# A change to a kernel

A Trainium2 kernel in Tile. Each change is traced through the code before it is run; then its result is given, and at the end why.

## The inputs

From the reference program:

~~~python
kernel_name = 'mk_conv_attn_hybrid_d2_conv_nhwc96_b0d37e'
~~~

The reference program's inputs, by name, type and shape:

~~~text
x: float32 [4, 64, 64, 96]
L0_conv_ln_gamma: float32 [96]
L0_conv_ln_beta: float32 [96]
L0_conv_W_in: float32 [96, 4896]
L0_conv_b_in: float32 [4896]
L0_conv_W_out: float32 [96, 96]
L0_conv_b_out: float32 [96]
L1_attn_Wqkv: float32 [96, 288]
L1_attn_bqkv: float32 [288]
L1_attn_Wff: float32 [96, 96]
L1_attn_bff: float32 [96]
L1_ffn_W1: float32 [384, 96]
L1_ffn_b1: float32 [384]
L1_ffn_W2: float32 [96, 384]
L1_ffn_b2: float32 [96]
~~~

## The kernel

This version passes the check below.

~~~python
from contextlib import ExitStack
import concourse.bass as bass
import concourse.tile as tile
from concourse import mybir
from concourse.masks import make_identity
from concourse._compat import with_exitstack
F32 = mybir.dt.float32
F32R = mybir.dt.float32r
F16 = mybir.dt.float16
F8 = mybir.dt.float8e5
AF = mybir.ActivationFunctionType
ALU = mybir.AluOpType
AX = mybir.AxisListType
P = 128
B, H, W, C = 4, 64, 64, 96
L = H * W
S = 16
CA = C + 1
J = 4
TC = P * J
NCH = L // TC
N = B * NCH
NCG = C // 32
NSH = S // 4
NT = NCG * NSH
G = 32
GR = C // G
HEADS = 6
D = C // HEADS
HID = 4 * C
NK = HID // P
A0, B0, C0 = 3 * C, 3 * C + C * S, 3 * C + 2 * C * S
FRONT = -22
GN0, GN_EVERY = 22, 6
FFN0 = 15
XBUFS = 2 * NCH + 5
DRAIN_EVERY = 2
@with_exitstack
def conv_attn_hybrid_kernel(
    ctx: ExitStack,
    tc: tile.TileContext,
    x: bass.AP,
    ln_gamma: bass.AP,
    ln_beta: bass.AP,
    w_in: bass.AP,
    b_in: bass.AP,
    w_out: bass.AP,
    b_out: bass.AP,
    wqkv: bass.AP,
    bqkv: bass.AP,
    wff: bass.AP,
    bff: bass.AP,
    w1: bass.AP,
    b1: bass.AP,
    w2: bass.AP,
    b2: bass.AP,
    out: bass.AP,
):
    nc = tc.nc
    PSUM = bass.MemoryType.PSUM
    ctx.enter_context(tc.manual_schedule())
    const = ctx.enter_context(tc.tile_pool(name="const", bufs=1))
    big = ctx.enter_context(tc.tile_pool(name="big", bufs=2))
    work = ctx.enter_context(tc.tile_pool(name="work", bufs=2))
    small = ctx.enter_context(tc.tile_pool(name="small", bufs=4))
    psum = ctx.enter_context(tc.tile_pool(name="psum", bufs=1, space=PSUM))
    BANKS = {"A": 2, "B": 1, "C": 1, "Y": 1, "M": 2, "G": 1}
    def bank(tag, shape, name):
        return psum.tile(shape, F32, tag=tag, name=name, bufs=BANKS[tag])
    x_v = x.rearrange("b h w c -> b (h w c)").rearrange(
        "b (i j p c) -> b i p j c", i=NCH, p=P, j=J
    )
    out_v = out.rearrange("b h w c -> b (h w c)").rearrange(
        "b (i j p c) -> b i p j c", i=NCH, p=P, j=J
    )
    xt = {}
    def load_x(b, i):
        t = big.tile([P, J, C], F32, tag="x", name=f"x_{b}_{i}", bufs=XBUFS)
        nc.sync.dma_start(t, x_v[b, i])
        xt[b, i] = t
    for i in range(NCH):
        load_x(0, i)
    gam = const.tile([C, 1], F32, name="gam")
    nc.scalar.dma_start(gam, ln_gamma.unsqueeze(1))
    bet = const.tile([C, 1], F32, name="bet")
    nc.scalar.dma_start(bet, ln_beta.unsqueeze(1))
    raw0 = big.tile([C, A0], F32, tag="x", name="raw0", bufs=XBUFS)
    nc.scalar.dma_start(raw0, w_in[:, 0:A0])
    raws, brows = {}, {}
    for k, c0 in enumerate((B0, A0, C0)):
        for cg in range(NCG):
            t = big.tile([C, 32 * S], F32, tag="xat", name=f"raw{k}{cg}", bufs=NCH + 2)
            n0 = c0 + cg * 32 * S
            nc.scalar.dma_start(t, w_in[:, n0 : n0 + 32 * S])
            raws[k, cg] = t
        brows[k] = work.tile([NCG, 32 * S], F32, tag="ch", name=f"brow{k}", bufs=6)
        nc.scalar.dma_start(
            brows[k], b_in[c0 : c0 + C * S].rearrange("(g n) -> g n", g=NCG)
        )
    b_dug = const.tile([C, 3], F32, name="b_dug")
    for k in range(3):
        nc.scalar.dma_start(b_dug[:, k : k + 1], b_in[k * C : (k + 1) * C].unsqueeze(1))
    ident = const.tile([P, P], F32, name="ident")
    make_identity(nc, ident)
    ones = const.tile([P, P], F32, name="ones")
    nc.gpsimd.memset(ones, 1.0)
    def blocks(name, heads, width, value):
        t = const.tile([C, heads, width], F32, name=name)
        nc.gpsimd.memset(t, value)
        nc.gpsimd.affine_select(
            out=t, in_=t, compare_op=ALU.is_ge, fill=0.0, base=0,
            pattern=[[-width, heads], [0, width]], channel_multiplier=1,
        )
        nc.gpsimd.affine_select(
            out=t, in_=t, compare_op=ALU.is_ge, fill=0.0, base=width - 1,
            pattern=[[width, heads], [0, width]], channel_multiplier=-1,
        )
        return t.rearrange("p h d -> p (h d)")
    third = blocks("third", G, GR, 1.0 / GR)
    mhalf = const.tile([P, J], F32, name="mhalf")
    nc.gpsimd.memset(mhalf, -0.5)
    def split_high(dst, src):
        nc.scalar.copy(dst[0:C, 0], src)
    def split_low(dst, src, engine):
        engine.tensor_tensor(dst[0:C, 1], src, dst[0:C, 0].bitcast(F32), ALU.subtract)
    def split_copies(dst):
        v = dst.bitcast(F32)
        nc.sync.dma_start(v[C:P, 0], v[64:C, 0])
        nc.sync.dma_start(v[C:P, 1], v[64:C, 1])
        nc.sync.dma_start(v[0:64, 2], v[0:64, 0])
        nc.sync.dma_start(v[64:P, 2], v[0:64, 1])
    def split_rows(xs, xl, lo):
        nc.sync.dma_start(xl[0:64, :].bitcast(F32), lo[0:64, :].bitcast(F32))
        nc.sync.dma_start(xl[64:P, :].bitcast(F32), lo[0:64, :].bitcast(F32))
        nc.sync.dma_start(xs[C:P, :].bitcast(F32), lo[64:C, :].bitcast(F32))
    def project(ps, wt, split):
        xs, xl = split
        for n, mv in enumerate((xs, xs, xl)):
            nc.tensor.matmul(ps, lhsT=wt[:, n], rhs=mv, start=(n == 0), stop=(n == 2))
    bets = const.tile([P, 2], F32R, name="bets")
    betl = const.tile([P, 2], F32R, name="betl")
    betlo = const.tile([C, 2], F32R, name="betlo")
    nc.scalar.copy(bets[0:C, :], bet.to_broadcast([C, 2]))
    nc.gpsimd.tensor_tensor(
        betlo, bet.to_broadcast([C, 2]), bets[0:C, :].bitcast(F32), ALU.subtract
    )
    split_rows(bets, betl, betlo)
    w_dug = const.tile([P, 3, 3 * C], F32R, name="w_dug")
    split_high(w_dug, raw0)
    split_low(w_dug, raw0, nc.gpsimd)
    split_copies(w_dug)
    w_bac = [const.tile([P, 3, NCG, NSH * P], F32R, name=f"w_{k}") for k in range(3)]
    b_bac = const.tile([P, 3, NCG, NSH], F32, name="b_bac")
    def cols(k, cg):
        return (
            w_bac[k][:, :, cg].rearrange("k n (s c) -> k n s c", s=S),
            raws[k, cg].rearrange("k (c s) -> k s c", s=S),
        )
    def high(k):
        for cg in range(NCG):
            split_high(*cols(k, cg))
    def low(k, engine):
        for cg in range(NCG):
            split_low(*cols(k, cg), engine)
        split_copies(w_bac[k].rearrange("k n g c -> k n (g c)"))
    def bias_dug():
        ps = bank("Y", [C, 3, 2], "dug_ps")
        for k in range(3):
            project(ps[:, k], w_dug[:, :, k * C : (k + 1) * C], (bets, betl))
        nc.vector.tensor_tensor(b_dug, b_dug, ps[:, :, 0], ALU.add)
    betd = []
    for nm, t in (("s", bets), ("l", betl)):
        m = const.tile([P, NCG, 4], F32R, name=f"betd_{nm}")
        nc.gpsimd.memset(m.bitcast(F32), 0.0)
        for cg in range(NCG):
            nc.gpsimd.tensor_copy(m[:, cg, cg : cg + 1], t[:, 0:1].bitcast(F32))
        betd.append(m)
    def bias(k):
        ps = bank("Y", [4, NSH * P], f"bias_ps{k}")
        for cg in range(NCG):
            for n, t in enumerate((betd[0], betd[0], betd[1])):
                nc.tensor.matmul(
                    ps, lhsT=t[:, cg, :], rhs=w_bac[k][:, n, cg],
                    start=(cg == 0 and n == 0), stop=(cg == NCG - 1 and n == 2),
                )
        row = work.tile([NCG, NSH * P], F32, tag="ch", name=f"bias{k}", bufs=6)
        nc.vector.tensor_tensor(
            row.rearrange("g (s c) -> g s c", s=S),
            ps[0:NCG].rearrange("g (s c) -> g s c", s=S),
            brows[k].rearrange("g (c s) -> g s c", s=S), ALU.add,
        )
        t_ps = bank("C", [P, NSH, NCG], f"biast_ps{k}")
        for sh in range(NSH):
            nc.tensor.transpose(
                t_ps[:, sh, :], row[:, sh * P : (sh + 1) * P], ident[:NCG, :NCG]
            )
        nc.vector.tensor_copy(b_bac[:, k], t_ps.rearrange("p h g -> p g h"))
    w_o = const.tile([CA, C], F32, name="w_o")
    nc.scalar.dma_start(w_o[0:C, :], w_out)
    nc.scalar.dma_start(w_o[C:CA, :], b_out.unsqueeze(0))
    w_qkv = const.tile([CA, 3 * C], F32, name="w_qkv")
    nc.scalar.dma_start(w_qkv[0:C, :], wqkv)
    nc.scalar.dma_start(w_qkv[C:CA, :], bqkv.unsqueeze(0))
    w_ff = const.tile([C, C], F32, name="w_ff")
    nc.scalar.dma_start(w_ff, wff)
    w_qt = const.tile([CA, CA], F32, name="w_qt")
    kvff = const.tile([CA, C], F32, name="kvff")
    nc.scalar.dma_start(kvff[C:CA, :], bff.unsqueeze(0))
    w1_q = const.tile([C, HID], F8, name="w1_q")
    w2_q = const.tile([P, NK, C], F8, name="w2_q")
    b1_q = const.tile([P, NK], F32, name="b1_q")
    b2_q = const.tile([P, C], F32, name="b2_q")
    w1_sb = big.tile([P, NK, C], F32, tag="x", name="w1_sb", bufs=XBUFS)
    nc.scalar.dma_start(w1_sb, w1.rearrange("(m p) k -> p m k", p=P))
    w2_sb = big.tile([C, HID], F32, tag="x", name="w2_sb", bufs=XBUFS)
    nc.scalar.dma_start(w2_sb, w2)
    b1_sb = big.tile([NK, P], F32, tag="x", name="b1_sb", bufs=XBUFS)
    nc.scalar.dma_start(b1_sb, b1.rearrange("(m p) -> m p", p=P))
    b2_sb = big.tile([P, C], F32, tag="x", name="b2_sb", bufs=XBUFS)
    nc.scalar.dma_start(b2_sb, b2.partition_broadcast(P))
    def weights_attention():
        nc.gpsimd.memset(w_qt[C:CA, :], 0.0)
        nc.gpsimd.memset(w_qt[C:CA, C:CA], 1.0)
        ps = bank("Y", [C, CA], "wq_ps")
        nc.tensor.transpose(ps, w_qkv[:, 0:C], ident[:CA, :CA])
        nc.vector.tensor_copy(w_qt[0:C, :], ps)
    def weights_ffn1():
        ps = bank("Y", [C, HID], "w1_ps")
        for m in range(NK):
            nc.tensor.transpose(ps[:, m * P : (m + 1) * P], w1_sb[:, m, :], ident)
        nc.vector.tensor_copy(w1_q, ps, saturate=False)
    def weights_ffn2():
        ps = bank("Y", [P, NK, C], "w2_ps")
        for m in range(NK):
            nc.tensor.transpose(ps[:, m, :], w2_sb[:, m * P : (m + 1) * P], ident[:C, :C])
        nc.vector.tensor_copy(w2_q, ps, saturate=False)
    def weights_bias():
        ps = bank("Y", [P, NK], "b1_ps")
        nc.tensor.transpose(ps, b1_sb, ident[:NK, :NK])
        b1_8 = small.tile([P, NK], F8, tag="b1_8", name="b1_8", bufs=1)
        nc.vector.tensor_copy(b1_8, ps, saturate=False)
        nc.vector.tensor_copy(b1_q, b1_8)
        b2_8 = small.tile([P, C], F8, tag="b2_8", name="b2_8", bufs=1)
        nc.vector.tensor_copy(b2_8, b2_sb, saturate=False)
        nc.vector.tensor_copy(b2_q, b2_8)
    yg = const.tile([CA, TC], F32, name="yg")
    nc.gpsimd.memset(yg[C:CA, :], 1.0)
    xa_t = []
    for r in range(2):
        t = const.tile([P, J, CA], F32, tag=f"xa{r}", name=f"xa{r}")
        nc.gpsimd.memset(t[:, :, C:CA], 1.0)
        xa_t.append(t)
    fold = const.tile([P, 32], F32, name="fold")
    hmask = []
    def late_constants():
        nc.gpsimd.tensor_tensor(fold, ident[:, 0:32], ident[:, 32:64], ALU.add)
        nc.gpsimd.tensor_tensor(fold, fold, ident[:, 64:96], ALU.add)
        nc.gpsimd.tensor_tensor(fold, fold, ident[:, 96:128], ALU.add)
        hmask.append(blocks("hmask", HEADS, D, D ** -0.5))
    gram_ps = bank("G", [CA, CA], "gram")
    nc.vector.memset(gram_ps, 0.0)
    def rsqrt(dst, var, eps):
        nc.gpsimd.tensor_scalar(dst, var, eps, None, ALU.add)
        nc.gpsimd.tensor_tensor(dst, dst, mhalf[:, : dst.shape[1]], ALU.pow)
    class LayerNorm:
        def __init__(self, eps, nm):
            self.eps, self.nm = eps, nm
        def stats(self, src):
            st = small.tile([P, J, 6], F32, tag="st", name=f"st_{self.nm}")
            self.mv = small.tile([P, J, 2], F32, tag="mv", name=f"mv_{self.nm}")
            for j in range(J):
                nc.vector.bn_stats(st[:, j, :], src[:, j, :])
            for j in range(J):
                nc.vector.bn_aggr(self.mv[:, j, :], st[:, j, :])
        def rstd(self):
            self.r = small.tile([P, J], F32, tag="rstd", name=f"rstd_{self.nm}")
            rsqrt(self.r, self.mv[:, :, 1], self.eps)
        def apply(self, dst, src):
            nmr = small.tile([P, J], F32, tag="nmr", name=f"nmr_{self.nm}")
            nc.vector.scalar_tensor_tensor(
                nmr, self.mv[:, :, 0], -1.0, self.r, ALU.mult, ALU.mult
            )
            for j in range(J):
                nc.scalar.activation(
                    dst[:, j, 0:C], src[:, j, :], AF.Identity,
                    bias=nmr[:, j : j + 1], scale=self.r[:, j : j + 1],
                )
        def apply_vector(self, dst, src):
            for j in range(J):
                nc.vector.tensor_scalar(
                    dst[:, j, 0:C], src[:, j, :], self.mv[:, j, 0:1], self.r[:, j : j + 1],
                    ALU.subtract, ALU.mult,
                )
    gn = {}
    def flat(t):
        return t.rearrange("p j c -> p (j c)")
    steps = {}
    def at(step, fn, *args):
        steps.setdefault(step, []).append((fn, args))
    class GroupNorm:
        def __init__(self, b):
            self.b = b
            self.mv = small.tile([C, 2], F32, tag="gmv", name=f"gmv_{b}", bufs=2)
        def transpose(self, n, tag):
            self.ps = bank(tag, [C, TC], f"gx_ps_{self.b}_{n}")
            for j in range(J):
                nc.tensor.transpose(
                    self.ps[:, j * P : (j + 1) * P], xt[self.b, n][:, j, :], ident
                )
        def stats(self, n):
            if n == 0:
                self.st = small.tile([C, NCH, 6], F32, tag="gst", name="gst_0", bufs=1)
            nc.vector.bn_stats(self.st[:, n, :], self.ps)
        def aggregate(self):
            nc.vector.bn_aggr(self.mv, self.st)
        def first(self):
            self.transpose(0, "B")
            t = small.tile([C, 1], F32, tag="gc", name=f"gc_{self.b}", bufs=2)
            nc.scalar.activation(self.ps, self.ps, AF.Copy, accum_out=t)
            self.c = small.tile([C, 1], F32, tag="gmc", name=f"gmc_{self.b}", bufs=2)
            nc.scalar.activation(self.c, t, AF.Copy, scale=-1.0 / TC)
            self.s = small.tile([C, 2, NCH], F32, tag="gsq", name=f"gsq_{self.b}", bufs=2)
        def sums(self, n):
            self.transpose(n, "B")
            for k, fn in enumerate((AF.Identity, AF.Square)):
                nc.scalar.activation(
                    self.ps, self.ps, fn, bias=self.c if k == 0 else 0.0,
                    accum_out=self.s[:, k, n : n + 1],
                )
        def moments(self):
            t = small.tile([C, 2], F32, tag="gt", name=f"gt_{self.b}", bufs=2)
            nc.vector.tensor_reduce(t, self.s, AX.X, ALU.add)
            nc.vector.tensor_scalar_mul(t, t, 1.0 / L)
            nc.vector.tensor_tensor(self.mv[:, 0:1], t[:, 0:1], self.c, ALU.subtract)
            nc.vector.tensor_tensor(t[:, 0:1], t[:, 0:1], t[:, 0:1], ALU.mult)
            nc.vector.tensor_tensor(self.mv[:, 1:2], t[:, 1:2], t[:, 0:1], ALU.subtract)
        def mean(self):
            ps = bank("M", [C, 2], f"gm_ps_{self.b}")
            nc.tensor.matmul(ps[:, 0:1], lhsT=third, rhs=self.mv[:, 0:1], start=True, stop=True)
            self.m = small.tile([C, 2], F32, tag="gm", name=f"gm_{self.b}", bufs=2)
            nc.vector.tensor_copy(self.m[:, 0:1], ps[:, 0:1])
            w = small.tile([C, 1], F32, tag="gw", name=f"gw_{self.b}", bufs=2)
            nc.vector.tensor_tensor(w, self.mv[:, 0:1], self.m[:, 0:1], ALU.subtract)
            nc.vector.scalar_tensor_tensor(
                w, w, w, self.mv[:, 1:2], ALU.mult, ALU.add
            )
            self.w = w
        def root(self):
            ps = bank("M", [C, 2], f"gv_ps_{self.b}")
            nc.tensor.matmul(ps[:, 0:1], lhsT=third, rhs=self.w, start=True, stop=True)
            v = small.tile([C, 1], F32, tag="gv", name=f"gv_{self.b}", bufs=2)
            nc.vector.tensor_scalar(v, ps[:, 0:1], 1e-5, None, ALU.add)
            nc.gpsimd.tensor_tensor(self.m[:, 1:2], v, mhalf[0:C, 0:1], ALU.pow)
        def diagonal(self):
            self.dg = small.tile([C, 2, C], F32, tag="gdg", name=f"gdg_{self.b}", bufs=1)
            for k in range(2):
                nc.scalar.activation(
                    self.dg[:, k, :], ident[0:C, 0:C], AF.Copy, scale=self.m[:, k : k + 1]
                )
        def spread(self):
            ps = bank("M", [P, 2, C], f"gmr_ps_{self.b}")
            nc.tensor.matmul(
                ps.rearrange("p k c -> p (k c)"), lhsT=ones[0:C, :],
                rhs=self.dg.rearrange("p k c -> p (k c)"), start=True, stop=True,
            )
            t = small.tile([P, 2, C], F32, tag="gmr", name=f"gmr_{self.b}", bufs=2)
            nc.scalar.copy(t, ps)
            gn[self.b] = [t[:, k, :].unsqueeze(1).to_broadcast([P, J, C]) for k in range(2)]
    def gn_first():
        q = GroupNorm(0)
        for n in range(NCH):
            q.transpose(n, "AM"[n % 2])
            q.stats(n)
        q.aggregate()
        q.mean()
        q.root()
        q.diagonal()
        q.spread()
    def group_norm(b, s0):
        q = {}
        def make():
            q["g"] = GroupNorm(b)
            q["g"].first()
        def call(name, *args):
            getattr(q["g"], name)(*args)
        at(s0 + GN0 - 6, make)
        for n in range(NCH):
            at(s0 + GN0 + GN_EVERY * n - 8, load_x, b, n)
            at(s0 + GN0 + GN_EVERY * n, call, "sums", n)
        e = s0 + GN0 + GN_EVERY * (NCH - 1) + 1
        for n, name in enumerate(("moments", "mean", "root", "diagonal", "spread")):
            at(e + n, call, name)
    split, rep, gate = {}, {}, {}
    def front(b, i, s0):
        nm = f"{b}_{i}"
        v, ln = {}, LayerNorm(1e-3, f"c_{nm}")
        def centre():
            v["t"] = big.tile([P, J, C], F32, tag="z", name=f"z_{nm}")
            nc.gpsimd.tensor_tensor(v["t"], xt[b, i], gn[b][0], ALU.subtract)
        def scale():
            nc.gpsimd.tensor_tensor(v["t"], v["t"], gn[b][1], ALU.mult)
        def transpose():
            v["ps"] = bank("M", [C, TC], f"xnt_ps_{nm}")
            for j in range(J):
                nc.tensor.transpose(v["ps"][:, j * P : (j + 1) * P], v["t"][:, j, :], ident)
        def high():
            v["xs"] = work.tile([P, TC], F32R, tag="xs", name=f"xs_{nm}")
            nc.scalar.activation(v["xs"][0:C, :], v["ps"], AF.Copy, scale=gam)
        def low():
            lo = work.tile([C, TC], F32R, tag="lo", name=f"lo_{nm}", bufs=1)
            v["xl"] = work.tile([P, TC], F32R, tag="xl", name=f"xl_{nm}")
            nc.vector.scalar_tensor_tensor(
                lo, v["ps"], gam, v["xs"][0:C, :].bitcast(F32), ALU.mult, ALU.subtract
            )
            split_rows(v["xs"], v["xl"], lo)
            split[b, i] = v["xs"], v["xl"]
        def copies(tag, src):
            for cg in range(NCG):
                t = work.tile([P, TC], F32, tag=tag, name=f"{tag}_{nm}_{cg}", bufs=5)
                for q in range(4):
                    nc.sync.dma_start(t[q * 32 : (q + 1) * 32, :], src[cg * 32 : (cg + 1) * 32, :])
                rep[tag, b, i, cg] = t
        def proj(k):
            ps = v["ps"] = bank("M", [C, TC], f"dug{k}_ps_{nm}")
            project(ps, w_dug[:, :, k * C : (k + 1) * C], split[b, i])
        def d_out():
            v["d"] = work.tile([C, TC], F32, tag="d", name=f"d_{nm}", bufs=1)
            nc.scalar.activation(v["d"], v["ps"], AF.Identity, bias=b_dug[:, 2:3])
            copies("d4", v["d"])
        def du_out():
            du = work.tile([C, TC], F32, tag="du", name=f"du_{nm}", bufs=1)
            nc.vector.scalar_tensor_tensor(
                du, v["ps"], b_dug[:, 0:1], v["d"], ALU.add, ALU.mult
            )
            copies("du4", du)
        def gate_out():
            gate[b, i] = work.tile([C, TC], F32, tag="gate", name=f"gate_{nm}")
            nc.scalar.activation(gate[b, i], v["ps"], AF.Sigmoid, bias=b_dug[:, 1:2])
        s = s0 + FRONT
        at(s, centre)
        at(s + 1, scale)
        at(s + 5, lambda: ln.stats(v["t"]))
        at(s + 6, ln.rstd)
        at(s + 7, lambda: ln.apply(v["t"], v["t"]))
        at(s + 10, transpose)
        at(s + 11, high)
        at(s + 11, low)
        at(s + 14, proj, 2)
        at(s + 15, d_out)
        at(s + 15, proj, 0)
        at(s + 16, du_out)
        at(s + 16, proj, 1)
        at(s + 17, gate_out)
    state = {}
    class Tile:
        def __init__(self, k):
            self.g, r = divmod(k, NT)
            self.sh, self.cg = divmod(r, NCG)
            self.b, self.i = divmod(self.g, NCH)
            self.nm = f"{self.b}_{self.i}_{self.sh}_{self.cg}"
            self.cols = slice(self.sh * P, (self.sh + 1) * P)
        def proj(self, tag, wt):
            ps = bank(tag, [P, TC], f"{tag}ps_{self.nm}")
            project(ps, wt[:, :, self.cg, self.cols], split[self.b, self.i])
            return ps
        def bias(self, k):
            return b_bac[:, k, self.cg, self.sh : self.sh + 1]
        def b_proj(self):
            self.b_ps = self.proj("B", w_bac[0])
        def b_copy(self):
            self.bu = work.tile([P, TC], F32, tag="bu", name=f"bu_{self.nm}", bufs=4)
            nc.scalar.activation(self.bu, self.b_ps, AF.Identity, bias=self.bias(0))
        def b_mul(self):
            nc.gpsimd.tensor_tensor(
                self.bu, self.bu, rep["du4", self.b, self.i, self.cg], ALU.mult
            )
        def a_proj(self):
            self.a_ps = self.proj("A", w_bac[1])
        def a_mul(self):
            nc.vector.scalar_tensor_tensor(
                self.a_ps, self.a_ps, self.bias(1), rep["d4", self.b, self.i, self.cg],
                ALU.add, ALU.mult,
            )
        def scan(self):
            self.h = work.tile([P, TC], F32, tag="h", name=f"h_{self.nm}", bufs=3)
            nc.vector.tensor_tensor_scan(
                self.h, self.a_ps, self.bu,
                0.0 if self.i == 0 else state[self.sh, self.cg], ALU.mult, ALU.add,
            )
        def keep(self):
            if self.i < NCH - 1:
                st = small.tile(
                    [P, 1], F32, tag=f"state{self.sh}{self.cg}", name=f"state_{self.nm}", bufs=2
                )
                nc.scalar.copy(st, self.h[:, TC - 1 : TC])
                state[self.sh, self.cg] = st
        def c_proj(self):
            self.c_ps = self.proj("C", w_bac[2])
        def c_mul(self):
            self.ch = work.tile([P, TC], F32, tag="ch", name=f"ch_{self.nm}", bufs=6)
            nc.vector.scalar_tensor_tensor(
                self.ch, self.c_ps, self.bias(2), self.h, ALU.add, ALU.mult
            )
    tiles = {}
    y_ps = {}
    def state_sum(b, i, sh):
        g = b * NCH + i
        if sh == 0:
            y_ps[g] = bank("Y", [C, TC], f"y_ps_{b}_{i}")
        for cg in range(NCG):
            nc.tensor.matmul(
                y_ps[g][cg * 32 : (cg + 1) * 32, :], lhsT=fold,
                rhs=tiles.pop(g * NT + NCG * sh + cg).ch,
                start=(sh == 0), stop=(sh == NSH - 1),
                tile_position=(0, 32 * cg), skip_group_check=True,
            )
    xat = {}
    def tail(b, i, s0):
        nm = f"{b}_{i}"
        v, ln = {}, LayerNorm(1e-5, f"a_{nm}")
        t, xa = xt[b, i], xa_t[i % 2]
        def gated():
            nc.vector.tensor_tensor(
                yg[0:C, :], y_ps.pop(b * NCH + i), gate.pop((b, i)), ALU.mult
            )
        def project_out():
            ps = v["ps"] = bank("M", [P, J, C], f"o_ps_{nm}")
            for j in range(J):
                nc.tensor.matmul(
                    ps[:, j, :], lhsT=yg[:, j * P : (j + 1) * P], rhs=w_o, start=True, stop=True
                )
        def residual():
            nc.vector.tensor_tensor(t, v["ps"], t, ALU.add)
        def gram():
            ps = v["ps"] = bank("M", [CA, J, P], f"xat_ps_{nm}")
            for j in range(J):
                nc.tensor.transpose(ps[:, j, :], xa[:, j, :], ident)
            for j in range(J):
                nc.tensor.matmul(
                    gram_ps, lhsT=xa[:, j, :], rhs=xa[:, j, :], start=False,
                    stop=(i == NCH - 1 and j == J - 1), skip_group_check=True,
                )
        def keep():
            xat[b, i] = big.tile([CA, J, P], F32, tag="xat", name=f"xat_{nm}", bufs=NCH + 2)
            nc.scalar.copy(xat[b, i], v["ps"])
        at(s0 + 1, gated)
        at(s0 + 2, project_out)
        at(s0 + 3, residual)
        at(s0 + 4, lambda: ln.stats(t))
        at(s0 + 5, ln.rstd)
        at(s0 + 6, lambda: ln.apply(xa, t))
        at(s0 + 7, gram)
        at(s0 + 8, keep)
    rmat = {}
    def attn_matrix(b, s0):
        v = {}
        def gram_out():
            v["g"] = work.tile([CA, CA], F32, tag="g_sb", name=f"g_sb_{b}", bufs=1)
            nc.vector.tensor_copy(v["g"], gram_ps)
            nc.vector.memset(gram_ps, 0.0)
        def mm(shape, nm, lhsT, rhs):
            v["ps"] = bank("M", shape, f"{nm}_ps_{b}")
            nc.tensor.matmul(v["ps"], lhsT=lhsT, rhs=rhs, start=True, stop=True)
        def gk():
            mm([CA, C], "gk", v["g"], w_qkv[:, C : 2 * C])
            v["gk"] = work.tile([CA, C], F32, tag="gk", name=f"gk_{b}", bufs=1)
            nc.vector.tensor_copy(v["gk"], v["ps"])
        def kv():
            mm([C, C], "kv", w_qkv[:, 2 * C : 3 * C], v["gk"])
            v["kv"] = work.tile([C, C], F32, tag="kv", name=f"kv_{b}", bufs=1)
            nc.vector.tensor_tensor(
                v["kv"], v["ps"], hmask[0], ALU.mult
            )
        def ff():
            mm([C, C], "f", v["kv"], w_ff)
            nc.vector.tensor_copy(kvff[0:C, :], v["ps"])
        def r():
            mm([CA, C], "r", w_qt, kvff)
            rmat[b] = work.tile([CA, C], F32, tag="rmat", name=f"rmat_{b}")
            nc.vector.tensor_copy(rmat[b], v["ps"])
        for n, fn in enumerate((gram_out, gk, kv, ff, r)):
            at(s0 + 8 + n, fn)
    def ffn(b, i, s0, drain):
        nm = f"{b}_{i}"
        v, ln = {}, LayerNorm(1e-5, f"f_{nm}")
        t = xt[b, i]
        def attention():
            ps = v["ps"] = bank("A" if drain else "M", [P, J, C], f"a_ps_{nm}")
            xa = xat.pop((b, i))
            for j in range(J):
                nc.tensor.matmul(
                    ps[:, j, :], lhsT=xa[:, j, :], rhs=rmat[b], start=True, stop=True
                )
        def residual():
            nc.vector.tensor_tensor(t, v["ps"], t, ALU.add)
        def apply():
            v["xn"] = work.tile([P, J, C], F32, tag="xn2", name=f"xn2_{nm}", bufs=1)
            (ln.apply_vector if drain else ln.apply)(v["xn"], t)
        def transpose():
            ps = bank("B" if drain else "M", [C, TC], f"xq_ps_{nm}")
            for j in range(J):
                nc.tensor.transpose(ps[:, j * P : (j + 1) * P], v["xn"][:, j, :], ident)
            v["xq"] = work.tile([C, TC], F8, tag="xq", name=f"xq_{nm}")
            nc.scalar.activation(v["xq"], ps, AF.Copy, saturate=False)
        def hidden(m):
            v["h", m] = bank(("C", "Y", "M")[m] if drain else "M", [P, TC], f"h_ps{m}_{nm}")
            nc.tensor.matmul(
                v["h", m], lhsT=w1_q[:, m * P : (m + 1) * P], rhs=v["xq"], start=True, stop=True
            )
        def relu(m):
            if m == 0:
                v["hq"] = work.tile([P, NK, TC], F8, tag="hq", name=f"hq_{nm}", bufs=1)
            h16 = work.tile([P, TC], F16, tag="h16", name=f"h16_{m}_{nm}")
            nc.scalar.copy(h16, v["h", m])
            hr = work.tile([P, TC], F16, tag="hr", name=f"hr_{m}_{nm}")
            bias = b1_q[:, m : m + 1]
            if drain:
                nc.vector.tensor_scalar(hr, h16, bias, 0.0, ALU.add, ALU.max)
            else:
                nc.scalar.activation(hr, h16, AF.Relu, bias=bias)
            v["hr", m] = hr
        def quant(m):
            nc.scalar.activation(v["hq"][:, m, :], v["hr", m], AF.Copy, saturate=False)
        def project_out():
            ps = v["ps"] = bank("M", [P, J, C], f"y2_ps_{nm}")
            for j in range(J):
                for m in range(NK):
                    nc.tensor.matmul(
                        ps[:, j, :], lhsT=v["hq"][:, m, j * P : (j + 1) * P], rhs=w2_q[:, m, :],
                        start=(m == 0), stop=(m == NK - 1),
                    )
        def round_out():
            v["y16"] = work.tile([P, J, C], F16, tag="y16", name=f"y16_{nm}", bufs=1)
            nc.scalar.copy(v["y16"], v["ps"])
        def bias_out():
            v["yb"] = work.tile([P, J, C], F16, tag="yb", name=f"yb_{nm}", bufs=1)
            nc.gpsimd.tensor_tensor(
                v["yb"], v["y16"], b2_q.unsqueeze(1).to_broadcast([P, J, C]), ALU.add
            )
        def store():
            o = work.tile([P, J, C], F32, tag="o", name=f"o_{nm}", bufs=1)
            nc.gpsimd.tensor_tensor(o, t, v["yb"], ALU.add)
            nc.sync.dma_start(out_v[b, i], o)
        at(s0, attention)
        at(s0 + 1, residual)
        at(s0 + 2, lambda: ln.stats(t))
        at(s0 + 3, ln.rstd)
        at(s0 + 4, apply)
        at(s0 + 5, transpose)
        for m in range(NK):
            at(s0 + 6 + m, hidden, m)
            at(s0 + 7 + m, relu, m)
            at(s0 + 7 + m + drain, quant, m)
        at(s0 + 10 + drain, project_out)
        at(s0 + 11 + drain, round_out)
        at(s0 + 12 + drain, bias_out)
        at(s0 + 13 + drain, store)
    high(0)
    low(0, nc.gpsimd)
    gn_first()
    high(1)
    low(1, nc.vector)
    high(2)
    at(FRONT, bias_dug)
    at(FRONT + 5, bias, 0)
    at(FRONT + 6, low, 2, nc.vector)
    at(FRONT + 10, bias, 1)
    at(FRONT + 14, bias, 2)
    at(FRONT + 10, late_constants)
    for n, fn in enumerate((weights_attention, weights_ffn1, weights_ffn2, weights_bias)):
        at(FRONT + 15 + n, fn)
    K = N * NT
    for b in range(B):
        for i in range(NCH):
            s0 = (b * NCH + i) * NT
            front(b, i, s0)
            for sh in range(NSH):
                at(s0 + NCG * (sh + 1), state_sum, b, i, sh)
            at(s0 + NT, tail, b, i, s0 + NT)
            if b < B - 1:
                at(s0 + NCH * NT + FFN0, ffn, b, i, s0 + NCH * NT + FFN0, False)
            else:
                e = K + FFN0 + DRAIN_EVERY * i
                at(e, ffn, b, i, e, True)
        if b + 1 < B:
            group_norm(b + 1, b * NCH * NT)
        at((b + 1) * NCH * NT, attn_matrix, b, (b + 1) * NCH * NT)
    def call(step):
        todo = steps.get(step, [])
        n = 0
        while n < len(todo):
            fn, args = todo[n]
            fn(*args)
            n += 1
    s = FRONT
    while s < K or any(q >= s for q in steps):
        for k in (s, s + 1, s + 2):
            if 0 <= k < K and k not in tiles:
                tiles[k] = Tile(k)
        if 0 <= s + 1 < K:
            tiles[s + 1].a_proj()
        if 0 <= s < K:
            tiles[s].c_proj()
        if 0 < s <= K:
            last.keep()
        if 0 <= s + 1 < K:
            tiles[s + 1].b_mul()
        if 0 <= s < K:
            last = tiles[s]
            last.scan()
        if 0 <= s + 1 < K:
            tiles[s + 1].a_mul()
        if 0 <= s < K:
            last.c_mul()
        call(s)
        if 0 <= s + 2 < K:
            tiles[s + 2].b_proj()
            tiles[s + 2].b_copy()
        s += 1
_INS = [
    "x", "L0_conv_ln_gamma", "L0_conv_ln_beta", "L0_conv_W_in", "L0_conv_b_in", "L0_conv_W_out",
    "L0_conv_b_out", "L1_attn_Wqkv", "L1_attn_bqkv", "L1_attn_Wff", "L1_attn_bff", "L1_ffn_W1",
    "L1_ffn_b1", "L1_ffn_W2", "L1_ffn_b2",
]
_OUTS = [((B, H, W, C), "float32")]
def kernel(**inputs):
    import numpy as _np
    import concourse.bacc as _bacc
    import concourse.tile as _tile
    from concourse import mybir as _mybir
    from concourse.bass_utils import run_bass_kernel_spmd as _run
    nc = _bacc.Bacc("TRN2", target_bir_lowering=False, num_devices=1)
    arrays, args = {}, []
    for name in _INS:
        a = _np.ascontiguousarray(inputs[name])
        arrays[f"in_{name}_dram"] = a
        args.append(nc.dram_tensor(f"in_{name}_dram", a.shape, _mybir.dt.from_np(a.dtype), kind="ExternalInput").ap())
    for i, (shape, dtype) in enumerate(_OUTS):
        dt = _mybir.dt.from_np(_np.dtype(dtype))
        args.append(nc.dram_tensor(f"out_{i}_dram", shape, dt, kind="ExternalOutput").ap())
    with _tile.TileContext(nc) as tc:
        conv_attn_hybrid_kernel(tc, *args)
    r = _run(nc, [arrays], core_ids=[0])
    got = tuple(r.results[0][f"out_{i}_dram"] for i in range(len(_OUTS)))
    return got[0]
~~~

## The check

Each version is built for the chip and then run in the instruction-level simulator with its race detector on. The run must end, and the outputs must be finite and agree with the reference within bounds. A version can fail by a data race, a semaphore race, a deadlock, NaN or inf, wrong values, a read of memory that it has not written, or a refusal by the build. The simulator fills memory that was never written with NaN and refuses most reads of bytes that still belong to an earlier tile. Tile gives a tile its slot at its first write; tiles of one tag take their slots in the order in which the code first writes them, while other ready work may be reordered; a deadlock over slots is found when the kernel is built.

## Change 1, to the kernel above

~~~diff
--- before.py
+++ after.py
@@ -31,9 +31,9 @@
 NK = HID // P
 A0, B0, C0 = 3 * C, 3 * C + C * S, 3 * C + 2 * C * S
 FRONT = -22
-GN0, GN_EVERY = 22, 6
-FFN0 = 15
-XBUFS = 2 * NCH + 5
+GN0, GN_EVERY = 24, 6
+FFN0 = 26
+XBUFS = 2 * NCH + 6
 DRAIN_EVERY = 2
 @with_exitstack
 def conv_attn_hybrid_kernel(
@@ -84,7 +84,7 @@
     nc.scalar.dma_start(gam, ln_gamma.unsqueeze(1))
     bet = const.tile([C, 1], F32, name="bet")
     nc.scalar.dma_start(bet, ln_beta.unsqueeze(1))
-    raw0 = big.tile([C, A0], F32, tag="x", name="raw0", bufs=XBUFS)
+    raw0 = big.tile([C, A0], F32, tag="xat", name="raw0", bufs=NCH + 2)
     nc.scalar.dma_start(raw0, w_in[:, 0:A0])
     raws, brows = {}, {}
     for k, c0 in enumerate((B0, A0, C0)):
@@ -93,7 +93,7 @@
             n0 = c0 + cg * 32 * S
             nc.scalar.dma_start(t, w_in[:, n0 : n0 + 32 * S])
             raws[k, cg] = t
-        brows[k] = work.tile([NCG, 32 * S], F32, tag="ch", name=f"brow{k}", bufs=6)
+        brows[k] = work.tile([NCG, 32 * S], F32, tag="ch", name=f"brow{k}", bufs=8)
         nc.scalar.dma_start(
             brows[k], b_in[c0 : c0 + C * S].rearrange("(g n) -> g n", g=NCG)
         )
@@ -183,7 +183,7 @@
                     ps, lhsT=t[:, cg, :], rhs=w_bac[k][:, n, cg],
                     start=(cg == 0 and n == 0), stop=(cg == NCG - 1 and n == 2),
                 )
-        row = work.tile([NCG, NSH * P], F32, tag="ch", name=f"bias{k}", bufs=6)
+        row = work.tile([NCG, NSH * P], F32, tag="ch", name=f"bias{k}", bufs=8)
         nc.vector.tensor_tensor(
             row.rearrange("g (s c) -> g s c", s=S),
             ps[0:NCG].rearrange("g (s c) -> g s c", s=S),
@@ -210,13 +210,13 @@
     w2_q = const.tile([P, NK, C], F8, name="w2_q")
     b1_q = const.tile([P, NK], F32, name="b1_q")
     b2_q = const.tile([P, C], F32, name="b2_q")
-    w1_sb = big.tile([P, NK, C], F32, tag="x", name="w1_sb", bufs=XBUFS)
+    w1_sb = work.tile([P, NK, C], F32, tag="ch", name="w1_sb", bufs=8)
     nc.scalar.dma_start(w1_sb, w1.rearrange("(m p) k -> p m k", p=P))
-    w2_sb = big.tile([C, HID], F32, tag="x", name="w2_sb", bufs=XBUFS)
+    w2_sb = work.tile([C, HID], F32, tag="ch", name="w2_sb", bufs=8)
     nc.scalar.dma_start(w2_sb, w2)
-    b1_sb = big.tile([NK, P], F32, tag="x", name="b1_sb", bufs=XBUFS)
+    b1_sb = work.tile([NK, P], F32, tag="h", name="b1_sb", bufs=2)
     nc.scalar.dma_start(b1_sb, b1.rearrange("(m p) -> m p", p=P))
-    b2_sb = big.tile([P, C], F32, tag="x", name="b2_sb", bufs=XBUFS)
+    b2_sb = work.tile([P, C], F32, tag="h", name="b2_sb", bufs=2)
     nc.scalar.dma_start(b2_sb, b2.partition_broadcast(P))
     def weights_attention():
         nc.gpsimd.memset(w_qt[C:CA, :], 0.0)
@@ -352,7 +352,7 @@
             nc.vector.tensor_scalar(v, ps[:, 0:1], 1e-5, None, ALU.add)
             nc.gpsimd.tensor_tensor(self.m[:, 1:2], v, mhalf[0:C, 0:1], ALU.pow)
         def diagonal(self):
-            self.dg = small.tile([C, 2, C], F32, tag="gdg", name=f"gdg_{self.b}", bufs=1)
+            self.dg = work.tile([C, 2, C], F32, tag="o", name=f"gdg_{self.b}", bufs=1)
             for k in range(2):
                 nc.scalar.activation(
                     self.dg[:, k, :], ident[0:C, 0:C], AF.Copy, scale=self.m[:, k : k + 1]
@@ -383,9 +383,9 @@
             q["g"].first()
         def call(name, *args):
             getattr(q["g"], name)(*args)
-        at(s0 + GN0 - 6, make)
+        at(s0 + GN0 - 1, make)
         for n in range(NCH):
-            at(s0 + GN0 + GN_EVERY * n - 8, load_x, b, n)
+            at(s0 + GN0 + GN_EVERY * n - 3, load_x, b, n)
             at(s0 + GN0 + GN_EVERY * n, call, "sums", n)
         e = s0 + GN0 + GN_EVERY * (NCH - 1) + 1
         for n, name in enumerate(("moments", "mean", "root", "diagonal", "spread")):
@@ -468,7 +468,7 @@
         def b_proj(self):
             self.b_ps = self.proj("B", w_bac[0])
         def b_copy(self):
-            self.bu = work.tile([P, TC], F32, tag="bu", name=f"bu_{self.nm}", bufs=4)
+            self.bu = work.tile([P, TC], F32, tag="bu", name=f"bu_{self.nm}", bufs=5)
             nc.scalar.activation(self.bu, self.b_ps, AF.Identity, bias=self.bias(0))
         def b_mul(self):
             nc.gpsimd.tensor_tensor(
@@ -482,7 +482,7 @@
                 ALU.add, ALU.mult,
             )
         def scan(self):
-            self.h = work.tile([P, TC], F32, tag="h", name=f"h_{self.nm}", bufs=3)
+            self.h = work.tile([P, TC], F32, tag="h", name=f"h_{self.nm}", bufs=2)
             nc.vector.tensor_tensor_scan(
                 self.h, self.a_ps, self.bu,
                 0.0 if self.i == 0 else state[self.sh, self.cg], ALU.mult, ALU.add,
@@ -497,12 +497,16 @@
         def c_proj(self):
             self.c_ps = self.proj("C", w_bac[2])
         def c_mul(self):
-            self.ch = work.tile([P, TC], F32, tag="ch", name=f"ch_{self.nm}", bufs=6)
+            self.ch = work.tile([P, TC], F32, tag="ch", name=f"ch_{self.nm}", bufs=8)
             nc.vector.scalar_tensor_tensor(
                 self.ch, self.c_ps, self.bias(2), self.h, ALU.add, ALU.mult
             )
     tiles = {}
     y_ps = {}
+    def pair_sum(k):
+        t = tiles.pop(k).ch
+        s = tiles[k - NCG].ch
+        nc.gpsimd.tensor_tensor(s, s, t, ALU.add)
     def state_sum(b, i, sh):
         g = b * NCH + i
         if sh == 0:
@@ -511,7 +515,7 @@
             nc.tensor.matmul(
                 y_ps[g][cg * 32 : (cg + 1) * 32, :], lhsT=fold,
                 rhs=tiles.pop(g * NT + NCG * sh + cg).ch,
-                start=(sh == 0), stop=(sh == NSH - 1),
+                start=(sh == 0), stop=(sh == NSH - 2),
                 tile_position=(0, 32 * cg), skip_group_check=True,
             )
     xat = {}
@@ -549,8 +553,8 @@
         at(s0 + 4, lambda: ln.stats(t))
         at(s0 + 5, ln.rstd)
         at(s0 + 6, lambda: ln.apply(xa, t))
-        at(s0 + 7, gram)
-        at(s0 + 8, keep)
+        at(s0 + 8, gram)
+        at(s0 + 9, keep)
     rmat = {}
     def attn_matrix(b, s0):
         v = {}
@@ -579,7 +583,7 @@
             rmat[b] = work.tile([CA, C], F32, tag="rmat", name=f"rmat_{b}")
             nc.vector.tensor_copy(rmat[b], v["ps"])
         for n, fn in enumerate((gram_out, gk, kv, ff, r)):
-            at(s0 + 8 + n, fn)
+            at(s0 + 10 + n, fn)
     def ffn(b, i, s0, drain):
         nm = f"{b}_{i}"
         v, ln = {}, LayerNorm(1e-5, f"f_{nm}")
@@ -597,22 +601,24 @@
             v["xn"] = work.tile([P, J, C], F32, tag="xn2", name=f"xn2_{nm}", bufs=1)
             (ln.apply_vector if drain else ln.apply)(v["xn"], t)
         def transpose():
-            ps = bank("B" if drain else "M", [C, TC], f"xq_ps_{nm}")
+            ps = bank("C" if drain else "M", [C, TC], f"xq_ps_{nm}")
             for j in range(J):
                 nc.tensor.transpose(ps[:, j * P : (j + 1) * P], v["xn"][:, j, :], ident)
-            v["xq"] = work.tile([C, TC], F8, tag="xq", name=f"xq_{nm}")
+            tag, bufs = ("bu", 5) if drain else ("xq", 1)
+            v["xq"] = work.tile([C, TC], F8, tag=tag, name=f"xq_{nm}", bufs=bufs)
             nc.scalar.activation(v["xq"], ps, AF.Copy, saturate=False)
         def hidden(m):
-            v["h", m] = bank(("C", "Y", "M")[m] if drain else "M", [P, TC], f"h_ps{m}_{nm}")
+            v["h", m] = bank("BYC"[m] if drain else "M", [P, TC], f"h_ps{m}_{nm}")
             nc.tensor.matmul(
                 v["h", m], lhsT=w1_q[:, m * P : (m + 1) * P], rhs=v["xq"], start=True, stop=True
             )
         def relu(m):
             if m == 0:
-                v["hq"] = work.tile([P, NK, TC], F8, tag="hq", name=f"hq_{nm}", bufs=1)
-            h16 = work.tile([P, TC], F16, tag="h16", name=f"h16_{m}_{nm}")
+                tag, bufs = ("ch", 8) if drain else ("hq", 1)
+                v["hq"] = work.tile([P, NK, TC], F8, tag=tag, name=f"hq_{nm}", bufs=bufs)
+            h16 = work.tile([P, TC], F16, tag="h16", name=f"h16_{m}_{nm}", bufs=1)
             nc.scalar.copy(h16, v["h", m])
-            hr = work.tile([P, TC], F16, tag="hr", name=f"hr_{m}_{nm}")
+            hr = work.tile([P, TC], F16, tag="hr", name=f"hr_{m}_{nm}", bufs=1)
             bias = b1_q[:, m : m + 1]
             if drain:
                 nc.vector.tensor_scalar(hr, h16, bias, 0.0, ALU.add, ALU.max)
@@ -622,7 +628,7 @@
         def quant(m):
             nc.scalar.activation(v["hq"][:, m, :], v["hr", m], AF.Copy, saturate=False)
         def project_out():
-            ps = v["ps"] = bank("M", [P, J, C], f"y2_ps_{nm}")
+            ps = v["ps"] = bank("A" if drain else "M", [P, J, C], f"y2_ps_{nm}")
             for j in range(J):
                 for m in range(NK):
                     nc.tensor.matmul(
@@ -646,15 +652,15 @@
         at(s0 + 2, lambda: ln.stats(t))
         at(s0 + 3, ln.rstd)
         at(s0 + 4, apply)
-        at(s0 + 5, transpose)
-        for m in range(NK):
-            at(s0 + 6 + m, hidden, m)
-            at(s0 + 7 + m, relu, m)
-            at(s0 + 7 + m + drain, quant, m)
-        at(s0 + 10 + drain, project_out)
-        at(s0 + 11 + drain, round_out)
-        at(s0 + 12 + drain, bias_out)
-        at(s0 + 13 + drain, store)
+        at(s0 + 6, transpose)
+        for m, d in enumerate((8, 9, 11)):
+            at(s0 + d, hidden, m)
+            at(s0 + d + 1, relu, m)
+            at(s0 + d + 1, quant, m)
+        at(s0 + (14 if drain else 17), project_out)
+        at(s0 + (15 if drain else 18), round_out)
+        at(s0 + (16 if drain else 19), bias_out)
+        at(s0 + (17 if drain else 20), store)
     high(0)
     low(0, nc.gpsimd)
     gn_first()
@@ -674,13 +680,15 @@
         for i in range(NCH):
             s0 = (b * NCH + i) * NT
             front(b, i, s0)
-            for sh in range(NSH):
-                at(s0 + NCG * (sh + 1), state_sum, b, i, sh)
-            at(s0 + NT, tail, b, i, s0 + NT)
+            for sh in range(0, NSH, 2):
+                for cg in range(NCG):
+                    at(s0 + NCG * (sh + 1) + cg + 1, pair_sum, s0 + NCG * (sh + 1) + cg)
+                at(s0 + NCG * (sh + 2) + 1, state_sum, b, i, sh)
+            at(s0 + NT, tail, b, i, s0 + NT + 1)
             if b < B - 1:
                 at(s0 + NCH * NT + FFN0, ffn, b, i, s0 + NCH * NT + FFN0, False)
             else:
-                e = K + FFN0 + DRAIN_EVERY * i
+                e = K + 16 + DRAIN_EVERY * i
                 at(e, ffn, b, i, e, True)
         if b + 1 < B:
             group_norm(b + 1, b * NCH * NT)
@@ -693,9 +701,11 @@
             fn(*args)
             n += 1
     s = FRONT
+    made = set()
     while s < K or any(q >= s for q in steps):
-        for k in (s, s + 1, s + 2):
-            if 0 <= k < K and k not in tiles:
+        for k in (s, s + 1, s + 2, s + 3):
+            if 0 <= k < K and k not in made:
+                made.add(k)
                 tiles[k] = Tile(k)
         if 0 <= s + 1 < K:
             tiles[s + 1].a_proj()
@@ -703,8 +713,8 @@
             tiles[s].c_proj()
         if 0 < s <= K:
             last.keep()
-        if 0 <= s + 1 < K:
-            tiles[s + 1].b_mul()
+        if 0 <= s + 2 < K:
+            tiles[s + 2].b_mul()
         if 0 <= s < K:
             last = tiles[s]
             last.scan()
@@ -713,9 +723,9 @@
         if 0 <= s < K:
             last.c_mul()
         call(s)
-        if 0 <= s + 2 < K:
-            tiles[s + 2].b_proj()
-            tiles[s + 2].b_copy()
+        if 0 <= s + 3 < K:
+            tiles[s + 3].b_proj()
+            tiles[s + 3].b_copy()
         s += 1
 _INS = [
     "x", "L0_conv_ln_gamma", "L0_conv_ln_beta", "L0_conv_W_in", "L0_conv_b_in", "L0_conv_W_out",
~~~

### Trace

1. Diff in order.
   - Constants: GN0 24, FFN0 26, XBUFS 22.
   - `raw0` moves to tag `xat`. `brows`, `row` and `ch` go to 8 slots.
   - `w1_sb` and `w2_sb` move to `ch`; `b1_sb` and `b2_sb` to `h`, now 2 slots. `dg` moves to `o`.
   - Group norm: `make` at GN0-1, loads 3 steps ahead. `bu` has 5 slots.
   - `pair_sum` is added; `state_sum` stops at sh=2. The tail shifts by one step and its gram by one more; `attn_matrix` starts at +10.
   - FFN: drain banks C, BYC and A. Drain `xq` is in `bu` and drain `hq` in `ch`; `xq`, `h16` and `hr` have one slot. The step offsets are new.
   - Main loop: `b_proj` three tiles ahead, `b_mul` two ahead, and a `made` set.

2. Setup tiles. `xat` takes `raw0` plus nine `raws`, 10 tiles in NCH+2 = 10 slots. `ch` takes 3 `brows`, 2 weights and 3 `bias` rows, 8 in 8. `h` takes b1 and b2, 2 in 2; both are read by step -4, before scan(0). No setup DMA waits on a later reader.

3. x slots. x(b+1,n) loads at 96b+21+6n; x(b,i) is last read at 96b+12i+142. The 23rd tile, x(2,6), is written at 153 and needs x(0,0), finished at 142. x(2,7) at 159 needs x(0,1) at 154. x(3,7) at 255 needs x(1,1) at 250. `make` at 23 follows the load at 21. All in order.

4. `xat`: tile g is written at 12g+22 and read at 12g+122. Its slot is wanted again at 12g+142. The last gram of batch 0 runs at 105, `gram_out` at 106, `r` at 110, the first ffn at 122, and the next batch's first gram at 117. The accumulator is zeroed between uses.

5. Pair sums. NT=12. For sh=0, `pair_sum` handles tiles s0+3..5 at s0+4..6, and `state_sum` runs at s0+7. For sh=2 they run at s0+10..12 and s0+13, and `gated` runs at s0+14. The column index is (sh, 4 states, 32 channels), and `fold` sums the states, so adding tiles of equal cg and adjacent sh keeps the sum. `start` at sh=0 and `stop` at sh=2 cover the two remaining matmuls. The Pool operands are in SBUF. ch(s0) is read at s0+7, before ch(s0+8) is written. Y is next taken at s0+19. Values hold.

6. Lookahead. b_proj(0) is at s=-3; its split comes from -11 and its bias from -17. du4 is produced at -6 and b_mul(0) runs at -2. The fifth `bu` slot covers the extra tile. xs is rewritten at s0+13 after its last read at s0+11. `h` with two slots holds because `keep` precedes the next scan. `made` stops re-creation after a pop.

7. Does `dg` in the single `o` slot block? For batch 2, `diagonal` is at 166 and `spread` at 167, while store(0,2) is also at 166, appended at run time and so after `diagonal`. Pool's store waits for the PE matmul of `spread`. That matmul needs an M bank freed by `keep` on ACT at 166, `dg` from ACT, and the preceding projections. None needs Pool work behind the store. It waits but finishes.

8. M banks. kv for batch 1 at 204 follows the front transpose, while relu1 of ffn(0,6) comes later in the list. PE waits for ACT's read of hidden1, and ACT does not wait for kv. The earlier kernel has the same kind of inversion: `r` at 204 sits before relu2, which frees hidden2. That rules out a builder allocating in one total program order. The same inversion recurs with kv for batch 2 at 300; other M uses have at most two live.

9. Drain alone. Transpose on C at +6 frees itself. hidden0 on B at +8 is read at +9; Y at +9 is read at +10. C at +11 is read at +12, before tile i+3's transpose there. A holds at most attention and the projection, in two banks. `xq` lives from +6 to +11, three at a time in five slots. `hq` has eight slots.

10. Drain beside the last ordinary ffn. ffn(2,7) starts at 276+96+26=398 and drain 0 at 400. `round_out` of (2,7) is at 416, ahead of drain 0's `bias_out`, so ACT waits for Pool there, and Pool's input dates from 415. At 417, `bias_out` of (2,7) is listed before drain 0's `store`, and `yb` has one slot. The new `yb` needs drain 0's `yb` released, and its reader is that store; both instructions are on Pool. Is this a cycle? It is if Pool keeps code order strictly. Under the stated rule only first writes of one tag keep order and other ready work may be reordered. The `o` write of drain 0 is ready: its t and `yb` exist, and the previous `o` was stored at 406. It may go first, which frees `yb`. The code under `tc.manual_schedule()` is not printed, so this remains the open risk.

11. `xn2` in the overlap: transpose(2,7) at 404 is listed before drain 0's apply at 404. `h16` and `hr` are consumed in the same step. These close in order.

12. Space per partition.
    - big: x 33792, xat 20480, z 3072, sum 57344.
    - work: xs, lo and xl 10240; d4 and du4 20480; d, du and gate 8192; bu 10240; h 4096; ch 16384; attention tiles 1924; FFN tiles 8704; sum 80260.
    - const: about 70100, of which w_bac is 55296.
    - small: 3968 with 32-byte padding.
    - The total is about 211700. The Trainium skill gives about 208 KiB usable, 212992 bytes. It fits narrowly.

13. Hazards. Each moved buffer is written under its new name by its DMA or ACT before its first read, and Tile generates the semaphores. The PSUM tiles in use together occupy separate banks. No unwritten read appears, and the bounds are unchanged.

14. Weighing. Values, indices and slot lifetimes close, and space fits by under 2 KiB. The riskiest new access is `yb` at step 417, closed only by drain 0's ready `store` being allowed ahead of the blocked `bias_out`. If Pool's order is fixed, a deadlock found at build would be the first failure. On the stated scheduling rule a pass is the likelier result.

Verdict before the run: it passes the check (chance of passing: 64 in 100).

### Result

The version deadlocked.

~~~text
DeadlockException: Deadlock detected!
Tile yb_2_7_15529 (needed by I-15530, InstTensorTensor from kernel.py::643) is waiting for a slot of tag 'yb' of pool 'work' (bufs=1); all of that tag's slots are held by yb_3_0_15480.
Tile y16_3_1_15534 (needed by I-15535, InstTensorCopy from kernel.py::640) is waiting for a slot of tag 'y16' of pool 'work' (bufs=1); all of that tag's slots are held by y16_2_7_15478.
Tile h_ps0_3_5_15577 (needed by I-15578, InstMatmult from kernel.py::612) is waiting for a slot of tag 'B' of pool 'psum' (bufs=1); all of that tag's slots are held by h_ps0_3_4_15505.
If the tiles on a line above must be live at the same time, raise bufs= for their tag or give some of them another tag.
  line 751, in kernel: with _tile.TileContext(nc) as tc:
~~~

## Trying a fix

Trace step 10 found this fault: `yb_2_7` at step 417 needs the slot of `yb_3_0`, whose last reader `store` stands later on Pool, in code order. The `y16_3_1` and `h_ps0_3_5` lines queue behind it. A repair must put ordinary `bias_out` beside its `store`, at +20.

~~~diff
--- before.py
+++ after.py
@@ -660,5 +660,5 @@
         at(s0 + (14 if drain else 17), project_out)
         at(s0 + (15 if drain else 18), round_out)
-        at(s0 + (16 if drain else 19), bias_out)
+        at(s0 + (16 if drain else 20), bias_out)
         at(s0 + (17 if drain else 20), store)
     high(0)
~~~

Pool now runs the store of (3,0) at 417, then bias and store of (2,7) at 418, then bias of (3,1). ACT's round of (3,1) at 417 waits for Pool's 418, whose inputs are older, so no cycle closes. At 166 the bias still precedes the store held by `dg`. Space is unchanged. A later race or value fault could still have been hidden by this build failure. Chance of passing: 80 in 100.

The patched version passed the check.

The run confirms that moving this one `bias_out` entry lets the build finish and every check pass; the patched version was not run on a chip. It cures the fault for the check. It gives up the one-step gap between ordinary bias and store, and nothing else of the change. The try's "must put ordinary `bias_out` beside its `store`" is too strong: a second slot for `yb`, as the message suggests, would also take away this wait, though that was not run.

## Why change 1 failed

The deciding rule: under `ctx.enter_context(tc.manual_schedule())` each engine keeps code order, so a tile's wait for a slot also holds back that engine's later work. The printed line and the refusal agree on this, though the scheduler's code is not printed.

Before the change FFN0 was 15: ffn(2,7) stored at 400, and drain 0's `bias_out` came at 412, so the single `yb` slot never had to serve both pipelines at once.

On a chip. The build stops while the instructions are being ordered, so no program exists and nothing reaches a chip.

The trace in hindsight. Step 10 went wrong. It listed the exact pair and stated "It is if Pool keeps code order strictly", then let drain 0's store go first because "other ready work may be reordered". It named `tc.manual_schedule()` but took it for an unknown. The hand-placed `at(step, ...)` calls, together with that printed line, show that the author fixes the order, so reordering on one engine should not have been relied on.

Step 8 prepared the error: its inversions are between engines, PE waiting for an ACT reader, and say nothing about a reader behind the waiter on one engine. Step 14 then rested the pass on the same assumption.

The recount of steps 3, 5 and 12 agrees: slot times, pair sums and the listed big and work bytes hold. Step 7's sharing of `o` by `dg` remains in the patched version and did not block it.

To carry over. When offsets of two overlapping pipelines change in a kernel under `tc.manual_schedule()`, list in code order, per engine, the writers and last readers of each tag they share. With one slot, a tile's first writer placed on the same engine before the last reader of the tile before it is a deadlock; with n slots it is one when all of that tag's slots are still held there by tiles whose last readers stand later on that engine. Waits that cross engines need the same check, because a cycle can also run over several engines.
